# Rebalancing ScalarE, VectorE and GpSimd work: layer-1 query/key cast steps, the shared gating range, and pre-activations of the last layer-0 FFN tile

A Trainium2 kernel in raw Bass, reviewed for correctness before it was run.

## The reference

~~~python
import numpy as np
import jax
import jax.numpy as jnp
def _softmax(x, axis=-1):
    return jax.nn.softmax(x, axis=axis)
def _gelu(x):
    return jax.nn.gelu(x, approximate=True)
def _silu(x):
    return jax.nn.silu(x)
def _sigmoid(x):
    return jax.nn.sigmoid(x)
def _layernorm(x, axis=-1, eps=1e-05):
    m = jnp.mean(x, axis=axis, keepdims=True)
    v = jnp.var(x, axis=axis, keepdims=True)
    return (x - m) / jnp.sqrt(v + eps)
def _scatter_add(tgt, idx, src, axis=0):
    return tgt.at[idx].add(src)
def _segment_sum(src, seg, n):
    return jax.ops.segment_sum(src, seg, n)
kernel_name = 'mk_seq_postln_d2_jaxref_r8_c25c16'
def setup_inputs(seed: int=0):
    np.random.seed(seed)
    _w = jnp.asarray
    def _L0_attn_setup():
        import jax, jax.numpy as jnp
        import numpy as np
        BS, N_CTX, WIDTH, HEADS = (4, 256, 128, 16)
        HEAD_DIM = WIDTH // HEADS
        key = jax.random.key(seed)
        k1, k2, k3 = jax.random.split(key, 3)
        init_scale = 0.02
        return {'x': jax.random.normal(k1, (BS, N_CTX, WIDTH), dtype=jnp.float32), 'Wqkv': jax.random.normal(k2, (WIDTH, 3 * WIDTH), dtype=jnp.float32) * init_scale, 'bqkv': jnp.zeros((3 * WIDTH,), dtype=jnp.float32), 'Wproj': jax.random.normal(k3, (WIDTH, WIDTH), dtype=jnp.float32) * init_scale, 'bproj': jnp.zeros((WIDTH,), dtype=jnp.float32)}
    _L0_attn_in = _L0_attn_setup()
    def _L0_ffn_setup():
        import jax, jax.numpy as jnp
        import numpy as np
        D_MODEL = 128
        EXPANSION = 4
        D_HIDDEN = D_MODEL * EXPANSION
        NUM_STAGES = int(np.log2(D_HIDDEN))
        def butterfly(y, weights, dim):
            lead = y.shape[:-1]
            for stage in range(weights.shape[0]):
                s = 2 ** stage
                nb = dim // (2 * s)
                yr = y.reshape(*lead, nb, 2, s)
                a = yr[..., 0, :]
                b = yr[..., 1, :]
                w = weights[stage].reshape(nb, s, 2, 2)
                na = w[..., 0, 0] * a + w[..., 0, 1] * b
                nb2 = w[..., 1, 0] * a + w[..., 1, 1] * b
                y = jnp.stack([na, nb2], axis=-2).reshape(*lead, dim)
            return y
        key = jax.random.key(seed)
        ks = jax.random.split(key, 6)
        B, S = (4, 256)
        x = jax.random.normal(ks[0], (B, S, D_MODEL), jnp.float32)
        W_exp = jax.random.normal(ks[1], (D_MODEL, D_HIDDEN), jnp.float32) * 0.02
        b_exp = jnp.zeros((D_HIDDEN,), jnp.float32)
        up_weights = jax.random.normal(ks[2], (NUM_STAGES, D_HIDDEN // 2, 2, 2), jnp.float32) * 0.02
        up_bias = jnp.zeros((D_HIDDEN,), jnp.float32)
        down_weights = jax.random.normal(ks[3], (NUM_STAGES, D_HIDDEN // 2, 2, 2), jnp.float32) * 0.02
        W_con = jax.random.normal(ks[4], (D_HIDDEN, D_MODEL), jnp.float32) * 0.02
        b_con = jnp.zeros((D_MODEL,), jnp.float32)
        down_bias = jnp.zeros((D_MODEL,), jnp.float32)
        return dict(x=x, W_exp=W_exp, b_exp=b_exp, up_weights=up_weights, up_bias=up_bias, down_weights=down_weights, W_con=W_con, b_con=b_con, down_bias=down_bias)
    _L0_ffn_in = _L0_ffn_setup()
    def _L1_attn_setup():
        import jax, jax.numpy as jnp
        import numpy as np
        B, S, E = (4, 256, 128)
        H, KVH = (16, 4)
        D = E // H
        QL, KVL = (64, 32)
        ROPE_BASE = 10000.0
        def _rope(x):
            d = x.shape[-1]
            inv_freq = 1.0 / ROPE_BASE ** (jnp.arange(0, d, 2, dtype=jnp.float32) / d)
            t = jnp.arange(x.shape[1], dtype=jnp.float32)
            freqs = jnp.outer(t, inv_freq)
            cos = jnp.cos(freqs)[None, :, None, :].astype(x.dtype)
            sin = jnp.sin(freqs)[None, :, None, :].astype(x.dtype)
            x1, x2 = (x[..., ::2], x[..., 1::2])
            r1 = x1 * cos - x2 * sin
            r2 = x1 * sin + x2 * cos
            return jnp.stack([r1, r2], axis=-1).reshape(x.shape)
        key = jax.random.key(seed)
        ks = jax.random.split(key, 7)
        s = 0.02
        return {'x': jax.random.normal(ks[0], (B, S, E), dtype=jnp.float32), 'Wqa': jax.random.normal(ks[1], (E, QL), dtype=jnp.float32) * s, 'Wqb': jax.random.normal(ks[2], (QL, E), dtype=jnp.float32) * s, 'Wkva': jax.random.normal(ks[3], (E, KVL), dtype=jnp.float32) * s, 'Wkvb': jax.random.normal(ks[4], (KVL, KVH * D * 2), dtype=jnp.float32) * s, 'Wout': jax.random.normal(ks[5], (E, E), dtype=jnp.float32) * s, 'bout': jax.random.normal(ks[6], (E,), dtype=jnp.float32) * s}
    _L1_attn_in = _L1_attn_setup()
    def _L1_ffn_setup():
        import jax, jax.numpy as jnp
        import numpy as np
        DIM = 128
        HIDDEN = 384
        SCALE = 1.0 / 127.0
        def _dequant(w_int, dtype):
            return w_int.astype(dtype) * jnp.asarray(SCALE, dtype)
        key = jax.random.key(seed)
        k_x, k_g, k_u, k_d = jax.random.split(key, 4)
        x = jax.random.normal(k_x, (4, 256, DIM), dtype=jnp.float32)
        w_gate = jax.random.randint(k_g, (HIDDEN, DIM), -127, 128, dtype=jnp.int32)
        w_up = jax.random.randint(k_u, (HIDDEN, DIM), -127, 128, dtype=jnp.int32)
        w_down = jax.random.randint(k_d, (DIM, HIDDEN), -127, 128, dtype=jnp.int32)
        return {'x': x, 'w_gate': w_gate, 'w_up': w_up, 'w_down': w_down}
    _L1_ffn_in = _L1_ffn_setup()
    _d = {'L0_attn_x': _L0_attn_in['x'], 'L0_attn_Wqkv': _L0_attn_in['Wqkv'], 'L0_attn_bqkv': _L0_attn_in['bqkv'], 'L0_attn_Wproj': _L0_attn_in['Wproj'], 'L0_attn_bproj': _L0_attn_in['bproj'], 'L0_ffn_W_exp': _L0_ffn_in['W_exp'], 'L0_ffn_b_exp': _L0_ffn_in['b_exp'], 'L0_ffn_up_weights': _L0_ffn_in['up_weights'], 'L0_ffn_up_bias': _L0_ffn_in['up_bias'], 'L0_ffn_down_weights': _L0_ffn_in['down_weights'], 'L0_ffn_W_con': _L0_ffn_in['W_con'], 'L0_ffn_b_con': _L0_ffn_in['b_con'], 'L0_ffn_down_bias': _L0_ffn_in['down_bias'], 'L1_attn_Wqa': _L1_attn_in['Wqa'], 'L1_attn_Wqb': _L1_attn_in['Wqb'], 'L1_attn_Wkva': _L1_attn_in['Wkva'], 'L1_attn_Wkvb': _L1_attn_in['Wkvb'], 'L1_attn_Wout': _L1_attn_in['Wout'], 'L1_attn_bout': _L1_attn_in['bout'], 'L1_ffn_w_gate': _L1_ffn_in['w_gate'], 'L1_ffn_w_up': _L1_ffn_in['w_up'], 'L1_ffn_w_down': _L1_ffn_in['w_down']}
    _x0 = _d['L0_attn_x']
    _d['L0_attn_x'] = jax.random.normal(jax.random.fold_in(jax.random.key(seed), 1), (8, 256, 128), dtype=_x0.dtype)
    del _x0
    return _d
def reference(L0_attn_x, L0_attn_Wqkv, L0_attn_bqkv, L0_attn_Wproj, L0_attn_bproj, L0_ffn_W_exp, L0_ffn_b_exp, L0_ffn_up_weights, L0_ffn_up_bias, L0_ffn_down_weights, L0_ffn_W_con, L0_ffn_b_con, L0_ffn_down_bias, L1_attn_Wqa, L1_attn_Wqb, L1_attn_Wkva, L1_attn_Wkvb, L1_attn_Wout, L1_attn_bout, L1_ffn_w_gate, L1_ffn_w_up, L1_ffn_w_down):
    def _L0_attn_ref(x, Wqkv, bqkv, Wproj, bproj):
        import jax, jax.numpy as jnp
        import numpy as np
        BS, N_CTX, WIDTH, HEADS = (4, 256, 128, 16)
        HEAD_DIM = WIDTH // HEADS
        bs, n_ctx, width = x.shape
        heads = HEADS
        d = width // heads
        qkv = x @ Wqkv + bqkv
        qkv = qkv.reshape(bs, n_ctx, heads, 3 * d)
        q, k, v = jnp.split(qkv, 3, axis=-1)
        scale = 1.0 / jnp.sqrt(jnp.asarray(d, dtype=x.dtype))
        scores = jnp.einsum('bqhd,bkhd->bhqk', q, k) * scale
        attn = jax.nn.softmax(scores, axis=-1)
        out = jnp.einsum('bhqk,bkhd->bqhd', attn, v)
        out = out.reshape(bs, n_ctx, width)
        return out @ Wproj + bproj
    def _L0_ffn_ref(x, W_exp, b_exp, up_weights, up_bias, down_weights, W_con, b_con, down_bias):
        import jax, jax.numpy as jnp
        import numpy as np
        D_MODEL = 128
        EXPANSION = 4
        D_HIDDEN = D_MODEL * EXPANSION
        NUM_STAGES = int(np.log2(D_HIDDEN))
        def butterfly(y, weights, dim):
            lead = y.shape[:-1]
            for stage in range(weights.shape[0]):
                s = 2 ** stage
                nb = dim // (2 * s)
                yr = y.reshape(*lead, nb, 2, s)
                a = yr[..., 0, :]
                b = yr[..., 1, :]
                w = weights[stage].reshape(nb, s, 2, 2)
                na = w[..., 0, 0] * a + w[..., 0, 1] * b
                nb2 = w[..., 1, 0] * a + w[..., 1, 1] * b
                y = jnp.stack([na, nb2], axis=-2).reshape(*lead, dim)
            return y
        h = jnp.einsum('bsd,dh->bsh', x, W_exp) + b_exp
        h = butterfly(h, up_weights, D_HIDDEN)
        h = jax.nn.gelu(h + up_bias, approximate=False)
        h = butterfly(h, down_weights, D_HIDDEN)
        y = jnp.einsum('bsh,hd->bsd', h, W_con) + b_con
        return y + down_bias
    def _L1_attn_ref(x, Wqa, Wqb, Wkva, Wkvb, Wout, bout):
        import jax, jax.numpy as jnp
        import numpy as np
        B, S, E = (4, 256, 128)
        H, KVH = (16, 4)
        D = E // H
        QL, KVL = (64, 32)
        ROPE_BASE = 10000.0
        def _rope(x):
            d = x.shape[-1]
            inv_freq = 1.0 / ROPE_BASE ** (jnp.arange(0, d, 2, dtype=jnp.float32) / d)
            t = jnp.arange(x.shape[1], dtype=jnp.float32)
            freqs = jnp.outer(t, inv_freq)
            cos = jnp.cos(freqs)[None, :, None, :].astype(x.dtype)
            sin = jnp.sin(freqs)[None, :, None, :].astype(x.dtype)
            x1, x2 = (x[..., ::2], x[..., 1::2])
            r1 = x1 * cos - x2 * sin
            r2 = x1 * sin + x2 * cos
            return jnp.stack([r1, r2], axis=-1).reshape(x.shape)
        b, s, _ = x.shape
        scale = D ** (-0.5)
        q = (x @ Wqa @ Wqb).reshape(b, s, H, D)
        kv = (x @ Wkva @ Wkvb).reshape(b, s, KVH, D, 2)
        k, v = (kv[..., 0], kv[..., 1])
        q = _rope(q)
        k = _rope(k)
        g = H // KVH
        k = jnp.repeat(k, g, axis=2)
        v = jnp.repeat(v, g, axis=2)
        scores = jnp.einsum('bqhd,bkhd->bhqk', q, k) * scale
        causal = jnp.triu(jnp.ones((s, s), dtype=bool), k=1)
        scores = jnp.where(causal[None, None], -jnp.inf, scores)
        w = jax.nn.softmax(scores, axis=-1)
        out = jnp.einsum('bhqk,bkhd->bqhd', w, v).reshape(b, s, E)
        return out @ Wout + bout
    def _L1_ffn_ref(x, w_gate, w_up, w_down):
        import jax, jax.numpy as jnp
        import numpy as np
        DIM = 128
        HIDDEN = 384
        SCALE = 1.0 / 127.0
        def _dequant(w_int, dtype):
            return w_int.astype(dtype) * jnp.asarray(SCALE, dtype)
        wg = _dequant(w_gate, x.dtype)
        wu = _dequant(w_up, x.dtype)
        wd = _dequant(w_down, x.dtype)
        gate = jnp.einsum('bsd,hd->bsh', x, wg)
        up = jnp.einsum('bsd,hd->bsh', x, wu)
        h = jax.nn.silu(gate) * up
        return jnp.einsum('bsh,dh->bsd', h, wd)
    x = L0_attn_x
    x = _layernorm(x + _L0_attn_ref(x, L0_attn_Wqkv, L0_attn_bqkv, L0_attn_Wproj, L0_attn_bproj), axis=-1)
    x = _layernorm(x + _L0_ffn_ref(x, L0_ffn_W_exp, L0_ffn_b_exp, L0_ffn_up_weights, L0_ffn_up_bias, L0_ffn_down_weights, L0_ffn_W_con, L0_ffn_b_con, L0_ffn_down_bias), axis=-1)
    x = _layernorm(x + _L1_attn_ref(x, L1_attn_Wqa, L1_attn_Wqb, L1_attn_Wkva, L1_attn_Wkvb, L1_attn_Wout, L1_attn_bout), axis=-1)
    x = _layernorm(x + _L1_ffn_ref(x, L1_ffn_w_gate, L1_ffn_w_up, L1_ffn_w_down), axis=-1)
    return x
_drawn_inputs = setup_inputs
def setup_inputs(seed=0):
    import zlib
    import numpy as np
    out = dict(_drawn_inputs(seed))
    spreads = {'L0_attn_bqkv': (0.0, 0.1),
     'L0_attn_bproj': (0.0, 0.1),
     'L0_ffn_b_exp': (0.0, 0.1),
     'L0_ffn_up_bias': (0.0, 0.1),
     'L0_ffn_b_con': (0.0, 0.1),
     'L0_ffn_down_bias': (0.0, 0.1)}
    factors = {'L0_attn_Wqkv': 8.0,
     'L1_attn_Wqa': 8.0,
     'L1_attn_Wqb': 8.0,
     'L1_attn_Wkva': 8.0,
     'L1_attn_Wkvb': 8.0,
     'L1_attn_Wout': 8.0,
     'L1_attn_bout': 4.212}
    for name, (base, spread) in spreads.items():
        noise = np.random.default_rng([zlib.crc32(name.encode()), seed]).standard_normal(out[name].shape)
        drawn = base * np.exp(spread * noise) if base else spread * noise
        out[name] = jnp.asarray(drawn.astype(out[name].dtype))
    for name, factor in factors.items():
        out[name] = (out[name] * factor).astype(out[name].dtype)
    return out
~~~

## The kernel before

This version passed the check below.

Parts that the change does not touch are left out, as marked.

~~~python
import numpy as np
import concourse.bass as bass
from concourse import mybir
from contextlib import ExitStack
NB = 8
T = 256
W = 128
P = 128
H = 16
D = W // H
TOK = NB * T
NT = TOK // P
QT = T // P
HU = 512
HC = HU // P
LOW = 7
HS = 384
SC = HS // P
DEQUANT = float(np.float32(1.0 / 127.0))
QLORA, KVLORA, KVH = 64, 32, 4
FT = 512
NF = TOK // FT
FS = FT // P
EPS = 1e-5
SCALE = float(D) ** -0.5
MASKED = -1e30
BATCHES = 2 * NB
HEADS = BATCHES * H
QUADS = HEADS // 4
STRIPS, GROUPS, STRIP = 4, 4, 32
PARTS, SPREADS = 2, 6
QK_RING, V_RING, E_RING, LN_RING, BANKS = 2, 3, 4, 3, 8
VCOL, VPAD, BLOCK = 32, 264, 32
FAC = 2 ** (LOW + 1) - 2
QUAD, LEAD = 4, 12
AT_MT, HURRY = (-4, 4), BATCHES - 2
AT_QK, AT_QK1, AT_ROPE, AT_HIGH, AT_LOW, AT_SPREAD, AT_CAST = (-44, -36), -48, -36, -32, -28, -24, (-16, -12)
AT_UP0, AT_GELU, AT_DN0, AT_LN0, AT_XT0 = (52, 52, 56, 56), 60, (64, 68), 72, 76
FFN1 = {b: ((40, 40, 48), 64, 68) for b in range(NB, BATCHES)}
FFN1.update({BATCHES - 4: ((40, 40, 52), 60, 68), BATCHES - 3: ((40, 44, 52), 60, 64),
             BATCHES - 2: ((36, 40, 40), 52, 56), BATCHES - 1: ((32, 32, 32), 40, 44)})
SHARED = range(NB, BATCHES - 4)
LATE_GATES = {(BATCHES - 3, 2): HEADS + 4, (BATCHES - 2, 0): HEADS + 8, (BATCHES - 2, 1): HEADS + 12, (BATCHES - 2, 2): HEADS + 12}
BXU, BXD, TURN, JOIN, BV, XB_AT, WF_AT, LATE = (4, 8), 16, 36, 36, 4, 16, 40, 0
AT_XB, AT_XB0 = 36, 88
FINAL = HEADS + 36
STEPS = range(0, FINAL, QUAD)
def batch_at(g, offset, layers=(0, 1)):
    b, rest = divmod(g - offset, H)
    return b if rest == 0 and 0 <= b < BATCHES and b // NB in layers else None
def attention_at(g, offset):
    for b in range(BATCHES):
        if g == H * b + offset + (QUAD if NB <= b < HURRY else 0):
            return b
    return None
def turned_at(g):
    for b in range(BATCHES):
        late = b % 2 == 0 if b < NB else b < BATCHES - 1
        if g == H * b + (AT_LN if b == BATCHES - 1 else AT_XT + QUAD if late else AT_XT):
            return b
    return None
def products_at(g):
    for b in range(BATCHES):
        first = 8 if b < NB and b % 2 == 0 else 12
        if g == H * b + first:
            return 2 * b
    b = attention_at(g, 16)
    return None if b is None else 2 * b + 1
AT_NORM, AT_PROJ, AT_LN, AT_XT = 20, 24, 28, 32
def projected_at(g):
    if g == 0:
        return 2
    for b in range(3, BATCHES):
        if g == H * b + (AT_QK[b % 2] if b < NB else AT_QK1):
            return b
    return None
def values_at(g):
    for b in range(1, BATCHES):
        if g == H * b - (4 if b <= NB else 8):
            return b
    return None
def ups_at(g):
    return [(b, c) for b in FFN1 for c in range(SC) if g == H * b + FFN1[b][0][c]]
def ffn1_at(g, i):
    for b in FFN1:
        if g == H * b + FFN1[b][i]:
            return b
    return None
def shared(i):
    return i // SC + NB in SHARED
def half_at(g, offsets):
    for t in range(2):
        if (b := batch_at(g, offsets[t])) is not None:
            return 2 * b + t
    return None
def order_of(m):
    return QUAD * (m // QUAD) + (m + 2) % QUAD + 1
def tile_at(g, offset):
    n, rest = divmod(g - offset, 2 * H)
    return n if rest == 0 and 0 <= n < NF else None
def block_kernel(nc, x_nat, x_t, wfirst, bfirst, wqk0, wv0, bqk0, bv0, wproj, bproj, u0, d0, fac_u, fac_d, bfw, bup, bcon, bdown,
                 wqa_t, wqb, wkva_t, wkvb, wout, bout, rope_c, rope_s, wi_all, const, causal, out):
    F32, F32R, I32 = mybir.dt.float32, mybir.dt.float32r, mybir.dt.int32
    ALU = mybir.AluOpType
    ACT = mybir.ActivationFunctionType
    AX = mybir.AxisListType
    ctx = ExitStack()
    with ctx:
        def sb(name, shape, dt=F32):
            return ctx.enter_context(nc.sbuf_tensor(name, shape, dt))
        def sem(name):
            return ctx.enter_context(nc.semaphore(name))
# ... lines 113 to 164 left out
        QK = sb("QK", [P, QK_RING, GROUPS, 2, T], F32R)
        V = sb("V", [P, V_RING, 4, VPAD])
# ... lines 167 to 171 left out
        E = sb("E", [P, E_RING, 4, 2 * T])
# ... lines 173 to 177 left out
        NA, N0, N1, NL = [{"r": sb(f"r_{k}", [P, n, W]), "stats": sb(f"stats_{k}", [P, n, 6]), "mv": sb(f"mv_{k}", [P, n, 2]),
                       "ve": sb(f"ve_{k}", [P, n]), "nm": sb(f"nm_{k}", [P, n]), "rstd": sb(f"rstd_{k}", [P, n]),
                       "ln": sb(f"ln_{k}", [P, ring, n, W])}
                      for k, n, ring in (("a", QT, LN_RING), ("f", FS, 2), ("g", QT, 2), ("l", QT, 1))]
        hid0 = part(room_a, 0, [HC, FT])
        hid1 = sb("hid1", [P, 2, SC, T])
        th = sb("th", [P, 2, T])
        gated = part(room_c, 8 * T, [2, T])
        banks = [ctx.enter_context(nc.psum_tensor(f"bank{i}", [P, 512], F32)) for i in range(BANKS)]
        ld = {n: sem(f"ld_{n}") for n in ("x0", "x1", "x", "first", "groups", "qk", "v", "id", "bf", "up", "bv", "bvc", "xb", "proj", "l1", "next", "rope", "gate")}
        v_clean, half_ready = sem("v_clean"), sem("half_ready")
        bv_ready, bproj_ready, xb0_ready, bnext_ready = sem("bv_ready"), sem("bproj_ready"), sem("xb0_ready"), sem("bnext_ready")
        last_ready = sem("last_ready")
        bv_ps = sem("bv_ps")
        idle_ready, first_ps, first_out, first_keys = sem("idle_ready"), sem("first_ps"), sem("first_out"), sem("first_keys")
        path_ready = [sem(f"path_ready{i}") for i in range(2)]
        mid_ready = sem("mid_ready")
        bx_ps, bx_out, bd_ps, bd_out = sem("bx_ps"), sem("bx_out"), sem("bd_ps"), sem("bd_out")
        up_ready, wup_ps, wup_ready, bhid_ready = sem("up_ready"), sem("wup_ps"), sem("wup_ready"), sem("bhid_ready")
        wl1_ps, wl1_ready, wf_ready = sem("wl1_ps"), sem("wl1_ready"), sem("wf_ready")
        pool_chain, dve_chain, act_chain = sem("pool_chain"), sem("dve_chain"), sem("act_chain")
        A = {n: sem(f"a_{n}") for n in (
            "qk_ps", "qk_out", "y_out", "rotated", "high_ready", "low_ready", "qk_ready", "v_ps", "v_ready", "sm_ps", "max_done", "mx_ready", "mt_ps", "mt_ready",
            "st_ps", "exp_done", "masked", "pv_ps", "turned", "rec_ready", "at_ready", "att_ready", "proj_ps",
            "res_done", "var_ready", "ln_ready", "xt_ps", "xt_ready", "xb_ready")}
        F0 = {n: sem(f"f0_{n}") for n in (
            "up_ps", "pre_ready", "hid_ready", "down_ps", "res_done", "var_ready", "ln_ready", "xt_ps", "xt_ready", "xb_ready")}
        F1 = {n: sem(f"f1_{n}") for n in (
            "up_ps", "th_ready", "gated", "product", "hid_ready", "down_ps", "res_done", "var_ready", "ln_ready")}
        spread_in = sem("spread_in")
        const_ready, mxp_clean = sem("const_ready"), sem("mxp_clean")
        swapped = [sem(f"swapped{i}") for i in range(2)]
        stored = [sem(f"stored{i}") for i in range(2)]
        def hidden_done(i):
            return (F1["product"], i + 1) if shared(i) else (F1["hid_ready"], i + 1 - SC * len(SHARED))
        def gate_done(i):
            return (F1["gated"], i + 1) if shared(i) else hidden_done(i)
        g_bank = {}
        block = ctx.enter_context(nc.Block())
        def over_partitions(vec):
            return vec.rearrange("(a n) -> a n", a=1).broadcast_to([P, W])
        def layer(b):
            return b // NB
        def place(m):
            b, h = divmod(m, H)
            return b, h // STRIPS, h % STRIPS
        @block.sync
        def _(sp):
            sp.dma_start(xt[:, 0:T], x_t[:, 0:T]).then_inc(ld["x0"], 16)
            sp.dma_start(wqk_sb[:, :, :], wqk0).then_inc(ld["qk"], 16)
            sp.dma_start(bqk_sb[:, :], bqk0).then_inc(ld["qk"], 16)
            sp.dma_start(xt[:, T:2 * T], x_t[:, T:2 * T]).then_inc(ld["x1"], 16)
            sp.dma_start(const_sb[:, :, :], const).then_inc(ld["id"], 16)
            sp.dma_start(xt[:, 2 * T:TOK], x_t[:, 2 * T:TOK]).then_inc(ld["x"], 16)
            sp.dma_start(wv_sb[:, :], wv0).then_inc(ld["v"], 16)
# ... lines 233 to 257 left out
            for g in STEPS:
# ... lines 259 to 270 left out
                if (b := ffn1_at(g - QUAD, 2)) is not None:
                    i = b - NB
                    sp.wait_ge(F1["ln_ready"], i + 1)
                    done = N1["ln"][:, i % 2, :, :] if b < BATCHES - 1 else NL["ln"][:, 0, :, :]
                    sp.dma_start(out[:, i * QT:(i + 1) * QT, :], done).then_inc(stored[i % 2], 16)
# ... lines 276 to 278 left out
        def _(pe):
            last_reader = {}
            claimed = [0]
            def take(i, task, semaphore, value):
# ... lines 283 to 286 left out
                return banks[i]
            def claim(task, semaphore, value, g=0):
                i = claimed[0]
                claimed[0] += 1
# ... lines 291 to 414 left out
            def project(b, bank):
# ... lines 416 to 421 left out
                elif b % 2 == 0:
                    pe.wait_ge(F0["xt_ready"], (b - NB) // 2 + 1)
                    if b == NB:
                        pe.wait_ge(wl1_ready, 1)
# ... lines 426 to 437 left out
            def turn_tokens(b, g):
                bank = claim(("xt", b), A["xt_ready"], b + 1, g)
                pe.wait_ge(A["ln_ready"], b + 1)
                for q in range(QT):
                    ins = nc.tensor.transpose(bank[:, q * P:(q + 1) * P], NA["ln"][:, b % LN_RING, q, :], id32[:, :])
                ins.then_inc(A["xt_ps"], 1)
            def project_out(b, g):
                bank = claim(("proj", b), A["res_done"], b + 1, g)
# ... lines 446 to 471 left out
            for g in STEPS:
                at = QUAD * (g // QUAD % 2)
                claimed[0] = 0 if g <= HEADS else claimed[0]
                if g + LEAD < HEADS:
                    step_scores(g, at)
                elif g < HEADS:
                    last_scores(g)
                if (b := projected_at(g)) is not None:
                    semaphore, value = (A["qk_out"], 2 * b) if layer(b) == 0 else (A["y_out"], b - NB + 1)
                    project(b, claim(("qk", b), semaphore, value, g))
                if (b := turned_at(g)) is not None and b < BATCHES - 1:
                    turn_tokens(b, g)
                if attention_at(g, AT_PROJ) == BATCHES - 1:
                    project_out(BATCHES - 1, g)
                if (n := tile_at(g, AT_XT0)) is not None:
                    bank = claim(("xt0", n), F0["xt_ready"], n + 1, g)
                    pe.wait_ge(F0["ln_ready"], n + 1)
                    for s in range(FS):
                        ins = nc.tensor.transpose(bank[:, s * P:(s + 1) * P], N0["ln"][:, n % 2, s, :], id32[:, :])
                    ins.then_inc(F0["xt_ps"], 1)
                for c in range(HC):
                    if (n := tile_at(g, AT_UP0[c])) is not None:
                        bank = claim(("up0", n, c), F0["pre_ready"], HC * n + c + 1, g)
                        if c == 0:
                            pe.wait_ge(A["xt_ready"], 2 * (n + 1))
                            if n == 0:
                                pe.wait_ge(wup_ready, 1)
                        nc.tensor.matmul(bank[:, :], wup[:, c * P:(c + 1) * P], xt[:, n * FT:(n + 1) * FT],
                                         start=True, stop=True).then_inc(F0["up_ps"], 1)
                for b, c in ups_at(g):
                    i = b - NB
                    bank = claim(("up1", i, c), *gate_done(SC * i + c), g)
                    if c == 0:
                        pe.wait_ge(A["xt_ready"], b + 1)
                        if i == 0:
                            pe.wait_ge(wf_ready, 2)
                    for s in range(2):
                        ins = nc.tensor.matmul(bank[:, s * T:(s + 1) * T], wf[:, s, c * P:(c + 1) * P],
                                               xt[:, i * T:(i + 1) * T], start=True, stop=True)
                    ins.then_inc(F1["up_ps"], 1)
                if (b := ffn1_at(g, 1)) is not None:
                    i = b - NB
                    bank = claim(("dn1", i), F1["res_done"], i + 1, g)
                    pe.wait_ge(*hidden_done(SC * i + SC - (2 if b == BATCHES - 1 else 1)))
                    for q in range(QT):
                        for c in range(SC):
                            if q == 0 and c == SC - 1 and b == BATCHES - 1:
                                pe.wait_ge(*hidden_done(SC * i + SC - 1))
                            ins = nc.tensor.matmul(bank[:, q * W:(q + 1) * W], hid1[:, i % 2, c, q * P:(q + 1) * P],
                                                   wf[:, 2, c * W:(c + 1) * W], start=(c == 0), stop=(c == SC - 1))
                    ins.then_inc(F1["down_ps"], 1)
                if turned_at(g) == BATCHES - 1:
                    turn_tokens(BATCHES - 1, g)
# ... lines 525 to 551 left out
                for half_tile in range(2):
                    if (n := tile_at(g, AT_DN0[half_tile])) is not None:
                        bank = claim(("dn0", n, half_tile), F0["res_done"], 2 * n + half_tile + 1, g)
                        if half_tile == 0:
                            pe.wait_ge(F0["hid_ready"], n + 1)
                            if n == 0:
                                pe.wait_ge(bd_out, 1)
                        for i in range(2):
                            for c in range(HC):
                                s = 2 * half_tile + i
                                ins = nc.tensor.matmul(bank[:, i * W:(i + 1) * W], hid0[:, c, s * P:(s + 1) * P], down[:, c, :],
                                                       start=(c == 0), stop=(c == HC - 1))
                        ins.then_inc(F0["down_ps"], 1)
                if g == BV:
                    bank = claim("bv", bproj_ready, 1, g)
# ... lines 567 to 597 left out
        def _(act):
# ... lines 599 to 610 left out
            def copy_maxima(n):
                act.wait_ge(A["mt_ps"], n + 1)
                if n >= 2:
                    act.wait_ge(A["st_ps"], 8 * (n - 1))
                act.activation(mt[:, n % 2, :], g_bank["mt", n][:, 0:T], ACT.Copy).then_inc(A["mt_ready"], 1)
            def copy_projection(b):
                act.wait_ge(A["qk_ps"], b)
# ... lines 618 to 638 left out
            def copy_values(b):
# ... lines 640 to 644 left out
                values = V[:, b % V_RING, :, 0:256].rearrange("p x (s c) -> p x s c", c=VCOL)[:, :, :, 0:D]
                act.activation(values, g_bank["v", b][:, 0:T].rearrange("p (x s d) -> p x s d", x=4, d=D), ACT.Copy)\
                    .then_inc(A["v_ready"], 1)
            copy_group(0)
            copy_projection(1)
            high_parts(1)
            copy_group(1)
            copy_group(2)
            act.wait_ge(ld["id"], 16)
            act.activation(const_r[:, :, :], const_sb[:, :, :], ACT.Copy).then_inc(const_ready, 1)
            copy_group(3)
            copy_values(0)
            copy_maxima(0)
            for g in STEPS:
                for m in range(g, min(g + QUAD, HEADS)):
                    a, j = divmod(m, QUAD)
                    act.wait_ge(A["st_ps"], m + 1)
                    if a >= E_RING:
                        act.wait_ge(A["pv_ps"], (a - E_RING) // 2 + 1)
                    n = 2 * T if layer(m // H) == 0 else T + P
                    act.activation(E[:, a % E_RING, j, 0:n], g_bank["exp", m][:, 0:n], ACT.Exp, scale=SCALE)\
                        .then_inc(A["exp_done"], 1)
                if (n := half_at(g, AT_CAST)) is not None and layer(n // 2) == 1:
                    b, t = divmod(n, 2)
                    act.wait_ge(spread_in, 16 * SPREADS * b)
                    act.wait_ge(A["st_ps"], H * (b - QK_RING) + 8 * (t + 1))
                    act.activation(QK[:, b % QK_RING, 2 * t:2 * t + 2, :, :], spread_qk[:, 2 * t:2 * t + 2, :, :], ACT.Copy).then_inc(A["qk_ready"], 1)
                if (b := projected_at(g)) is not None:
                    copy_projection(b)
                if (b := turned_at(g)) is not None:
                    act.wait_ge(A["xt_ps"], b + 1)
                    x0 = (b % NB) * T
                    act.activation(xt[:, x0:x0 + T], g_bank["xt", b][:, 0:T], ACT.Copy).then_inc(A["xt_ready"], 1)
                if (n := tile_at(g, AT_XT0)) is not None:
                    act.wait_ge(F0["xt_ps"], n + 1)
                    act.activation(xt[:, n * FT:(n + 1) * FT], g_bank["xt0", n][:, :], ACT.Copy).then_inc(F0["xt_ready"], 1)
                for c in range(HC):
                    if (n := tile_at(g, AT_UP0[c])) is not None:
                        if n == 0 and c == 0:
                            act.wait_ge(bhid_ready, 1)
                        if n and c == 0:
                            act.wait_ge(F0["down_ps"], 2 * n)
                        act.wait_ge(F0["up_ps"], HC * n + c + 1)
                        act.activation(hid0[:, c, :], g_bank["up0", n, c][:, :], ACT.Identity, bias=bhid[:, c:c + 1]).then_inc(F0["pre_ready"], 1)
                for b, c in ups_at(g):
                    i = SC * (b - NB) + c
                    act.wait_ge(F1["up_ps"], i + 1)
                    if shared(i):
                        if c == 0 and b >= NB + 2:
                            act.wait_ge(F1["down_ps"], b - NB - 1)
                        act.activation(hid1[:, b % 2, c, :], g_bank["up1", b - NB, c][:, T:2 * T], ACT.Copy)
                    if i >= 2:
                        act.wait_ge(*gate_done(i - 2))
                    act.activation(th[:, i % 2, :], g_bank["up1", b - NB, c][:, 0:T], ACT.Tanh, scale=0.5)\
                        .then_inc(F1["th_ready"], 1)
                if (b := values_at(g)) is not None:
                    copy_values(b)
                if (n := half_at(g, AT_MT)):
                    copy_maxima(n)
                if (b := projected_at(g)) is not None and layer(b) == 0:
                    high_parts(b)
                if (b := batch_at(g, AT_HIGH, (1,))) is not None:
                    high_parts(b)
                if (n := tile_at(g, AT_GELU)) is not None:
                    act.wait_ge(F0["pre_ready"], HC * (n + 1))
                    act.activation(hid0[:, :, :], hid0[:, :, :], ACT.Gelu).then_inc(F0["hid_ready"], 1)
                if g == JOIN:
                    act.wait_ge(wl1_ps, 1)
                    act.activation(wl1[:, :, :], g_bank["join"][:, 0:3 * W].rearrange("p (s w) -> p s w", s=3), ACT.Copy)\
                        .then_inc(wl1_ready, 1)
                for i in range(2):
                    if g == BXU[i]:
                        act.wait_ge(bx_ps, i + 1)
                        act.activation(up[0][:, 2 * i:2 * i + 2, :],
                                       g_bank["bxu", i][:, 0:2 * (W + 1)].rearrange("p (c w) -> p c w", c=2), ACT.Copy).then_inc(bx_out, 1)
                if g == BXD:
                    act.wait_ge(bd_ps, 1)
                    act.activation(down[:, :, :], g_bank["bxd"][:, :].rearrange("p (c w) -> p c w", c=HC), ACT.Copy).then_inc(bd_out, 1)
                if g == TURN:
                    act.wait_ge(wup_ps, 1)
                    act.activation(wup[:, :], g_bank["turn"][:, :], ACT.Copy).then_inc(wup_ready, 1)
        @block.vector
        def _(dve):
            links = [0]
            def link(ins):
                links[0] += 1
                ins.then_inc(dve_chain, 1)
                dve.wait_ge(dve_chain, links[0])
            def statistics(N, first, n, var_ready):
                for s in range(first, first + n):
                    ins = nc.vector.bn_stats(N["stats"][:, s, :], N["r"][:, s, :])
                link(ins)
                for s in range(first, first + n):
                    ins = nc.vector.bn_aggr(N["mv"][:, s, :], N["stats"][:, s, :])
                ins.then_inc(var_ready, 1)
            nc.vector.memset(idle[:, :], 0.0).then_inc(idle_ready, 1)
            def normalise_last(N, parity, ln_ready):
                for s in range(QT):
                    ins = nc.vector.tensor_scalar(N["ln"][:, parity, s, :], N["r"][:, s, :], N["mv"][:, s, 0:1],
                                                  N["rstd"][:, s:s + 1], ALU.subtract, ALU.mult)
                ins.then_inc(ln_ready, 1)
            nc.vector.memset(V[:, :, :, :], 0.0).then_inc(v_clean, 1)
            dve.wait_ge(v_clean, 1)
            for e in range(2):
# ... lines 749 to 772 left out
            def part_maxima(n):
# ... lines 774 to 780 left out
                link(nc.vector.tensor_copy(high, found))
                nc.vector.tensor_tensor(low, found, high.bitcast(F32), ALU.subtract).then_inc(A["mx_ready"], 1)
            def gate(b, c):
                i = SC * (b - NB) + c
# ... lines 785 to 794 left out
                if c == 0 and b >= NB + 2:
                    dve.wait_ge(F1["down_ps"], b - NB - 1)
                nc.vector.tensor_tensor(hid1[:, b % 2, c, :], bank[:, T:2 * T], gated[:, i % 2, :], ALU.mult)\
                    .then_inc(F1["hid_ready"], 1)
            def step_statistics(g):
                if (b := attention_at(g, AT_PROJ)) is not None:
                    dve.wait_ge(A["res_done"], b + 1)
                    statistics(NA, 0, QT, A["var_ready"])
                for half_tile in range(2):
                    if (n := tile_at(g, AT_DN0[half_tile])) is not None:
                        i = 2 * n + half_tile
                        dve.wait_ge(F0["res_done"], i + 1)
                        statistics(N0, 2 * half_tile, 2, F0["var_ready"])
            dve.wait_ge(first_ps, 1)
            dve.wait_ge(ld["first"], 32)
            nc.vector.tensor_scalar(whole[:, 0, 1, :], g_bank["keys"][:, T:2 * T], bfirst_sb[:, 0, 1:2], None, ALU.add)\
                .then_inc(first_keys, 1)
            for m in range(LEAD):
                maximum(m // QUAD * QUAD + (m + 2) % QUAD)
                if m % 8 == 7:
                    part_maxima(m // 8)
            for g in STEPS:
                for m in (g + LEAD + 2, g + LEAD + 3):
                    if g + LEAD < HEADS:
                        maximum(m)
                if g <= NB * H:
                    step_statistics(g - QUAD)
                for m in (g + LEAD, g + LEAD + 1):
                    if g + LEAD < HEADS:
                        maximum(m)
                if g + LEAD < HEADS and (g + LEAD) % 8 == QUAD:
                    part_maxima((g + LEAD) // 8)
                if g == H * (BATCHES - 1) + AT_LN:
                    b = BATCHES - 1
                    dve.wait_ge(last_ready, 1)
                    dve.wait_ge(A["xt_ps"], b - LN_RING + 1)
                    dve.wait_ge(F1["res_done"], b - NB - LN_RING + 1)
                    normalise_last(NA, b % LN_RING, A["ln_ready"])
                for b, c in ups_at(g):
                    if (b, c) not in LATE_GATES:
                        gate(b, c)
                if (b := ffn1_at(g, 1)) is not None:
                    i = b - NB
                    dve.wait_ge(F1["down_ps"], i + 1)
                    dve.wait_ge(A["ln_ready"], b + 1)
                    if i and b < BATCHES - 1:
                        dve.wait_ge(F1["ln_ready"], i)
                    nc.vector.tensor_tensor((N1 if b < BATCHES - 1 else NL)["r"][:, :, :], g_bank["dn1", i][:, 0:T].rearrange("p (q w) -> p q w", q=QT),
                                            NA["ln"][:, b % LN_RING, :, :], ALU.add).then_inc(F1["res_done"], 1)
                if (b := attention_at(g, AT_PROJ)) is not None:
                    dve.wait_ge(A["proj_ps"], b + 1)
                    if layer(b) == 0 and b % 2 == 0:
                        dve.wait_ge(xb0_ready, b // 2 + 1)
                    if layer(b) == 1 and b % 2 == 0:
                        dve.wait_ge(F0["xb_ready"], (b - NB) // 2 + 1)
                    if b:
                        dve.wait_ge(A["ln_ready"], b)
                    x0 = QT * (b % NB)
                    nc.vector.tensor_tensor(NA["r"][:, :, :], g_bank["proj", b][:, 0:T].rearrange("p (q w) -> p q w", q=QT),
                                            xb[:, x0:x0 + QT, :], ALU.add).then_inc(A["res_done"], 1)
                if (n := products_at(g)) is not None:
                    b, t = divmod(n, 2)
                    dve.wait_ge(A["pv_ps"], n + 1)
                    if b:
                        dve.wait_ge(A["at_ready"], b)
                    nc.vector.transpose(turned[:, t, :], g_bank["pv", n][:, 0:T]).then_inc(A["turned"], 1)
                for half_tile in range(2):
                    if (n := tile_at(g, AT_DN0[half_tile])) is not None:
                        i = 2 * n + half_tile
                        dve.wait_ge(F0["down_ps"], i + 1)
                        dve.wait_ge(A["xb_ready"], 2 * (n + 1))
                        if n:
                            dve.wait_ge(F0["ln_ready"], n)
                        part = slice(2 * half_tile, 2 * half_tile + 2)
                        nc.vector.tensor_tensor(N0["r"][:, part, :], g_bank["dn0", n, half_tile][:, 0:T].rearrange("p (s w) -> p s w", s=2),
                                                xb[:, 2 * i:2 * i + 2, :], ALU.add).then_inc(F0["res_done"], 1)
                if (b := attention_at(g, AT_NORM)) is not None:
                    dve.wait_ge(A["at_ready"], b + 1)
# ... lines 873 to 876 left out
                if (b := attention_at(g, 16)) is not None:
# ... lines 878 to 880 left out
                    found = turned[:, :, :].rearrange("p t (x c) -> p (t x) c", c=BLOCK)
                    nc.vector.reciprocal(rec[:, :, :], found[:, :, 2 * D:2 * D + 2]).then_inc(A["rec_ready"], 1)
                if (b := ffn1_at(g, 1)) is not None:
                    i = b - NB
                    dve.wait_ge(F1["res_done"], i + 1)
                    statistics(N1 if b < BATCHES - 1 else NL, 0, QT, F1["var_ready"])
                    if b == BATCHES - 1:
# ... lines 888 to 897 left out
                if g == BV - QUAD:
                    dve.wait_ge(ld["id"], 16)
                    dve.wait_ge(ld["bvc"], 16)
                    nc.vector.tensor_scalar(bv_all[:, :], id32[:, :], 0.0, bv_sb[:, 0:1], ALU.mult, ALU.add).then_inc(bv_ready, 1)
                if g == BV:
                    dve.wait_ge(bv_ps, 1)
                    nc.vector.tensor_tensor(bproj_sb[:, :], g_bank["bv"][:, 0:W], bproj_sb[:, :], ALU.add).then_inc(bproj_ready, 1)
        @block.gpsimd
        def _(pool):
# ... lines 907 to 911 left out
            def inverse(N, n):
                link(nc.gpsimd.tensor_scalar(N["ve"][:, :], N["mv"][:, :, 1], 1.0, EPS, ALU.mult, ALU.add))
                return nc.gpsimd.tensor_tensor(N["rstd"][:, :], N["ve"][:, :], half[:, 0:n], ALU.pow)
            def normalise(N, n, parity, ln_ready):
                nc.gpsimd.tensor_scalar(N["nm"][:, :], N["mv"][:, :, 0], -1.0, 0.0, ALU.mult, ALU.add)
                link(inverse(N, n))
                for s in range(n):
                    ins = nc.gpsimd.tensor_scalar(N["ln"][:, parity, s, :], N["r"][:, s, :], N["nm"][:, s:s + 1],
                                                  N["rstd"][:, s:s + 1], ALU.add, ALU.mult)
                ins.then_inc(ln_ready, 1)
            def paths(i):
                for s in range(1, LOW):
# ... lines 924 to 954 left out
            for g in STEPS:
# ... lines 956 to 977 left out
                if g == H * (BATCHES - 1) + AT_LN:
                    pool.wait_ge(A["var_ready"], BATCHES)
                    inverse(NA, QT).then_inc(last_ready, 1)
                if (b := ffn1_at(g, 2)) is not None and b >= HURRY:
                    pool.wait_ge(F1["var_ready"], b - NB + 1)
                    inverse(N1 if b < BATCHES - 1 else NL, QT).then_inc(last_ready, 1)
                for b, c in ups_at(g - QUAD):
# ... lines 985 to 989 left out
                if (b := attention_at(g, AT_LN)) is not None and b < BATCHES - 1:
                    if b == 0:
                        pool.wait_ge(half_ready, 1)
                    pool.wait_ge(A["var_ready"], b + 1)
                    if b >= LN_RING:
                        pool.wait_ge(A["xt_ps"], b - LN_RING + 1)
                    if b >= NB + LN_RING:
                        pool.wait_ge(F1["res_done"], b - NB - LN_RING + 1)
                    normalise(NA, QT, b % LN_RING, A["ln_ready"])
                if (b := batch_at(g, AT_XB, (0,))) is not None:
                    pool.wait_ge(A["ln_ready"], b + 1)
                    dst, src = xb[:, QT * b:QT * (b + 1), :], NA["ln"][:, b % LN_RING, :, :]
                    if b == 0:
                        pool.wait_ge(bnext_ready, 1)
                    nc.gpsimd.tensor_tensor(dst, src, bcon_sb[:, :].unsqueeze(1).broadcast_to([P, QT, W]), ALU.add)\
                        .then_inc(A["xb_ready"], 1)
                if (n := tile_at(g, AT_LN0)) is not None:
                    pool.wait_ge(F0["var_ready"], 2 * (n + 1))
                    if n >= 2:
                        pool.wait_ge(F0["xt_ps"], n - 1)
                    normalise(N0, FS, n % 2, F0["ln_ready"])
                if (n := tile_at(g, AT_XB0)) is not None:
                    pool.wait_ge(F0["ln_ready"], n + 1)
                    nc.gpsimd.tensor_tensor(xb[:, FS * n:FS * (n + 1), :], N0["ln"][:, n % 2, :, :],
                                            bout_sb[:, :].unsqueeze(1).broadcast_to([P, FS, W]), ALU.add).then_inc(F0["xb_ready"], 1)
                if (b := ffn1_at(g, 2)) is not None and b < HURRY:
                    i = b - NB
                    pool.wait_ge(F1["var_ready"], i + 1)
                    if i >= 2:
                        pool.wait_ge(stored[i % 2], 16 * (i // 2))
                    normalise(N1, QT, i % 2, F1["ln_ready"])
                if (b := batch_at(g, AT_ROPE, (1,))) is not None:
# ... lines 1022 to 1026 left out
                    link(nc.gpsimd.tensor_tensor(rs[:, :, :], rs[:, :, :], ropes_sb[:, :, :], ALU.mult))
                    nc.gpsimd.tensor_tensor(qk[:, :, :], ry[:, :, :], rs[:, :, :], ALU.add).then_inc(A["rotated"], 1)
                if (b := batch_at(g, AT_LOW)) is not None and b > 1:
                    low_parts(b)
                if (n := tile_at(g, XB_AT)) is not None:
# ... lines 1032 to 1034 left out
                    rows = xb[:, FS * n:FS * (n + 1), :]
                    nc.gpsimd.tensor_tensor(rows, rows, bproj_sb[:, :].unsqueeze(1).broadcast_to([P, FS, W]), ALU.add).then_inc(xb0_ready, 1)
                    if n == 0:
                        pool.wait_ge(ld["next"], 64)
                        nc.gpsimd.tensor_tensor(bcon_sb[:, :], bcon_sb[:, :], bdown_sb[:, :], ALU.add).then_inc(bnext_ready, 1)
                if g == BXD - 3 * QUAD:
                    pool.wait_ge(ld["bf"], 64)
# ... lines 1042 to 1051 left out
                if g == BXD + 2 * QUAD:
                    pool.wait_ge(up_ready, 1)
                    mix(up[1][:, :, :], up[0][:, :, :], 0, 1, W + 1, up_ready)
                    pool.wait_ge(up_ready, 2)
                    nc.gpsimd.tensor_tensor(bhid[:, :], up[0][:, :, W], bup_sb[:, :], ALU.add).then_inc(bhid_ready, 1)
                if g == WF_AT:
                    pool.wait_ge(ld["gate"], 16)
# ... lines 1059 to 1144 left out
_ORDER = ["x_nat", "x_t", "wfirst", "bfirst", "wqk0", "wv0", "bqk0", "bv0", "wproj", "bproj", "u0", "d0", "fac_u", "fac_d", "bfw", "bup", "bcon",
          "bdown", "wqa_t", "wqb", "wkva_t", "wkvb", "wout", "bout", "rope_c", "rope_s", "wi_all", "const", "causal"]
def kernel(**inputs):
# ... lines 1148 to 1152 left out
    args = [nc.dram_tensor(k, v.shape, mybir.dt.from_np(v.dtype), kind="ExternalInput").ap() for k, v in arrays.items()]
    out = nc.dram_tensor("out", (P, NT, W), mybir.dt.float32, kind="ExternalOutput").ap()
# ... lines 1155 to 1158 left out
~~~

## The change

The change moves work off ScalarE and VectorE where each is busy. The layer-1 casts of the spread query/key parts run one step earlier (`AT_CAST1`). One more batch joins the gating path that VectorE shares with ScalarE and GpSimd. For the last layer-0 FFN tile, VectorE evacuates and biases hidden chunks 0 and 2 while ScalarE keeps 1 and 3, with a new semaphore `pre_vector` and a helper `pre_done` giving the semaphore and count for each chunk.

~~~diff
--- before.py
+++ after.py
@@ -33,14 +33,14 @@
 VCOL, VPAD, BLOCK = 32, 264, 32
 FAC = 2 ** (LOW + 1) - 2
 QUAD, LEAD = 4, 12
 AT_MT, HURRY = (-4, 4), BATCHES - 2
-AT_QK, AT_QK1, AT_ROPE, AT_HIGH, AT_LOW, AT_SPREAD, AT_CAST = (-44, -36), -48, -36, -32, -28, -24, (-16, -12)
+AT_QK, AT_QK1, AT_ROPE, AT_HIGH, AT_LOW, AT_SPREAD, AT_CAST, AT_CAST1 = (-44, -36), -48, -36, -32, -28, -24, (-16, -12), (-20, -16)
 AT_UP0, AT_GELU, AT_DN0, AT_LN0, AT_XT0 = (52, 52, 56, 56), 60, (64, 68), 72, 76
 FFN1 = {b: ((40, 40, 48), 64, 68) for b in range(NB, BATCHES)}
 FFN1.update({BATCHES - 4: ((40, 40, 52), 60, 68), BATCHES - 3: ((40, 44, 52), 60, 64),
              BATCHES - 2: ((36, 40, 40), 52, 56), BATCHES - 1: ((32, 32, 32), 40, 44)})
-SHARED = range(NB, BATCHES - 4)
+SHARED = range(NB, BATCHES - 3)
 LATE_GATES = {(BATCHES - 3, 2): HEADS + 4, (BATCHES - 2, 0): HEADS + 8, (BATCHES - 2, 1): HEADS + 12, (BATCHES - 2, 2): HEADS + 12}
 BXU, BXD, TURN, JOIN, BV, XB_AT, WF_AT, LATE = (4, 8), 16, 36, 36, 4, 16, 40, 0
 AT_XB, AT_XB0 = 36, 88
 FINAL = HEADS + 36
@@ -87,8 +87,10 @@
             return b
     return None
 def shared(i):
     return i // SC + NB in SHARED
+def by_vector(n, c):
+    return n == NF - 1 and c % 2 == 0
 def half_at(g, offsets):
     for t in range(2):
         if (b := batch_at(g, offsets[t])) is not None:
             return 2 * b + t
@@ -200,15 +202,19 @@
             "qk_ps", "qk_out", "y_out", "rotated", "high_ready", "low_ready", "qk_ready", "v_ps", "v_ready", "sm_ps", "max_done", "mx_ready", "mt_ps", "mt_ready",
             "st_ps", "exp_done", "masked", "pv_ps", "turned", "rec_ready", "at_ready", "att_ready", "proj_ps",
             "res_done", "var_ready", "ln_ready", "xt_ps", "xt_ready", "xb_ready")}
         F0 = {n: sem(f"f0_{n}") for n in (
-            "up_ps", "pre_ready", "hid_ready", "down_ps", "res_done", "var_ready", "ln_ready", "xt_ps", "xt_ready", "xb_ready")}
+            "up_ps", "pre_ready", "pre_vector", "hid_ready", "down_ps", "res_done", "var_ready", "ln_ready", "xt_ps", "xt_ready", "xb_ready")}
         F1 = {n: sem(f"f1_{n}") for n in (
             "up_ps", "th_ready", "gated", "product", "hid_ready", "down_ps", "res_done", "var_ready", "ln_ready")}
         spread_in = sem("spread_in")
         const_ready, mxp_clean = sem("const_ready"), sem("mxp_clean")
         swapped = [sem(f"swapped{i}") for i in range(2)]
         stored = [sem(f"stored{i}") for i in range(2)]
+        def pre_done(n, c):
+            if by_vector(n, c):
+                return F0["pre_vector"], c // 2 + 1
+            return F0["pre_ready"], HC * n + (c // 2 + 1 if n == NF - 1 else c + 1)
         def hidden_done(i):
             return (F1["product"], i + 1) if shared(i) else (F1["hid_ready"], i + 1 - SC * len(SHARED))
         def gate_done(i):
             return (F1["gated"], i + 1) if shared(i) else hidden_done(i)
@@ -490,9 +496,9 @@
                         ins = nc.tensor.transpose(bank[:, s * P:(s + 1) * P], N0["ln"][:, n % 2, s, :], id32[:, :])
                     ins.then_inc(F0["xt_ps"], 1)
                 for c in range(HC):
                     if (n := tile_at(g, AT_UP0[c])) is not None:
-                        bank = claim(("up0", n, c), F0["pre_ready"], HC * n + c + 1, g)
+                        bank = claim(("up0", n, c), *pre_done(n, c), g)
                         if c == 0:
                             pe.wait_ge(A["xt_ready"], 2 * (n + 1))
                             if n == 0:
                                 pe.wait_ge(wup_ready, 1)
@@ -663,9 +669,9 @@
                         act.wait_ge(A["pv_ps"], (a - E_RING) // 2 + 1)
                     n = 2 * T if layer(m // H) == 0 else T + P
                     act.activation(E[:, a % E_RING, j, 0:n], g_bank["exp", m][:, 0:n], ACT.Exp, scale=SCALE)\
                         .then_inc(A["exp_done"], 1)
-                if (n := half_at(g, AT_CAST)) is not None and layer(n // 2) == 1:
+                if (n := half_at(g, AT_CAST1)) is not None and layer(n // 2) == 1:
                     b, t = divmod(n, 2)
                     act.wait_ge(spread_in, 16 * SPREADS * b)
                     act.wait_ge(A["st_ps"], H * (b - QK_RING) + 8 * (t + 1))
                     act.activation(QK[:, b % QK_RING, 2 * t:2 * t + 2, :, :], spread_qk[:, 2 * t:2 * t + 2, :, :], ACT.Copy).then_inc(A["qk_ready"], 1)
@@ -678,12 +684,12 @@
                 if (n := tile_at(g, AT_XT0)) is not None:
                     act.wait_ge(F0["xt_ps"], n + 1)
                     act.activation(xt[:, n * FT:(n + 1) * FT], g_bank["xt0", n][:, :], ACT.Copy).then_inc(F0["xt_ready"], 1)
                 for c in range(HC):
-                    if (n := tile_at(g, AT_UP0[c])) is not None:
+                    if (n := tile_at(g, AT_UP0[c])) is not None and not by_vector(n, c):
                         if n == 0 and c == 0:
                             act.wait_ge(bhid_ready, 1)
-                        if n and c == 0:
+                        if n and (c == 0 or by_vector(n, c - 1)):
                             act.wait_ge(F0["down_ps"], 2 * n)
                         act.wait_ge(F0["up_ps"], HC * n + c + 1)
                         act.activation(hid0[:, c, :], g_bank["up0", n, c][:, :], ACT.Identity, bias=bhid[:, c:c + 1]).then_inc(F0["pre_ready"], 1)
                 for b, c in ups_at(g):
@@ -705,9 +711,11 @@
                     high_parts(b)
                 if (b := batch_at(g, AT_HIGH, (1,))) is not None:
                     high_parts(b)
                 if (n := tile_at(g, AT_GELU)) is not None:
-                    act.wait_ge(F0["pre_ready"], HC * (n + 1))
+                    act.wait_ge(*pre_done(n, HC - 1))
+                    if by_vector(n, HC - 2):
+                        act.wait_ge(*pre_done(n, HC - 2))
                     act.activation(hid0[:, :, :], hid0[:, :, :], ACT.Gelu).then_inc(F0["hid_ready"], 1)
                 if g == JOIN:
                     act.wait_ge(wl1_ps, 1)
                     act.activation(wl1[:, :, :], g_bank["join"][:, 0:3 * W].rearrange("p (s w) -> p s w", s=3), ACT.Copy)\
@@ -829,8 +837,15 @@
                     dve.wait_ge(last_ready, 1)
                     dve.wait_ge(A["xt_ps"], b - LN_RING + 1)
                     dve.wait_ge(F1["res_done"], b - NB - LN_RING + 1)
                     normalise_last(NA, b % LN_RING, A["ln_ready"])
+                for c in range(HC):
+                    if (n := tile_at(g, AT_UP0[c])) is not None and by_vector(n, c):
+                        if c == 0:
+                            dve.wait_ge(F0["down_ps"], 2 * n)
+                        dve.wait_ge(F0["up_ps"], HC * n + c + 1)
+                        nc.vector.tensor_scalar(hid0[:, c, :], g_bank["up0", n, c][:, :], bhid[:, c:c + 1], None, ALU.add)\
+                            .then_inc(F0["pre_vector"], 1)
                 for b, c in ups_at(g):
                     if (b, c) not in LATE_GATES:
                         gate(b, c)
                 if (b := ffn1_at(g, 1)) is not None:
~~~

## The check

The check is the build for the chip, then a run in the instruction-level simulator with its race detector on. The run must end, and the outputs must be finite and agree with the reference within bounds. The ways it can end:

A. it passes
B. a data race: two accesses to the same memory (SBUF, PSUM or DRAM) that nothing orders, a PSUM bank conflict among them
C. a semaphore race: a wait that different increments can meet, or an increment or clear that is not ordered with a wait and can change what the wait sees
D. deadlock or hang: instructions wait on each other for ever, whether the build finds the cycle, the simulator stops, or the run times out
E. NaN or inf turns up in an output or on the way
F. wrong values: finite, but they differ from the reference by more than the check allows
G. a read of memory that was never written or still holds another tile's data, or an access out of bounds
H. the build refuses the kernel: no space, an operand or instruction that the hardware rules do not allow, or a check of the builder such as low-precision accumulation
I. the chip stops the program with an error

## The review, before the run

**Split pre-activations (n = 3).**
- `by_vector` holds for c = 0 and 2. `pre_done` gives `pre_vector` 1 and 2 for these, and `pre_ready` 13 and 14 for c = 1 and 3. Tiles 0 to 2 leave `pre_ready` at 12, so ScalarE's two remaining increments reach exactly 14. Each semaphore has one incrementing engine.
- The PE claim uses `*pre_done(n, c)`, so each bank's next taker waits for the engine that really reads it.
- GELU waits `pre_done(3, 3)` = 14 and, because `by_vector(n, HC - 2)` holds, `pre_vector` 2. All four chunks are covered. For n < 3 the first wait is 4n+4, as before.
- Reuse of `hid0`: VectorE waits `F0["down_ps"], 2 * n` = 6 at c = 0, and c = 2 follows in order. ScalarE skips c = 0, but `by_vector(n, c - 1)` makes it wait at c = 1. Tile 2's matmul reads and its in-place GELU therefore come first.
- `bhid`: VectorE never waits on `bhid_ready`. The order is transitive: GpSimd increments `bhid_ready`, ScalarE waits on it at tile 0, its GELU feeds `hid_ready`, PE waits on that, and VectorE waits on `down_ps` 6. Closed.
- Operand form: PSUM input, a [P,1] SBUF scalar, `None`, `ALU.add`. This matches the existing `whole[:, 0, 1, :]` instruction.
- Cycle check at step 148: VectorE's new wait for `up_ps` 13 comes after all of that step's `maximum` calls. PE's up-projection needs `xt_ready` 8 (ScalarE, step 144) and a free bank. The bank's reader should be a maximum or exp of this step or an earlier reader. Step 152 is alike, with `up_ps` 15. GELU runs at 156.

**Shared range now 8..12.**
- Batch 12 is i = 12..14. Its ups run at steps 232, 232 and 244, so GpSimd multiplies at 236 and 248, and the down matmul at 252 waits `product` 15.
- The non-shared count starts at i = 15 with `i + 1 - 15` = 1, matching VectorE's first remaining `hid_ready`.
- `hid1[:, 0]`: ScalarE waits `down_ps` 3 (batch 10, step 224) before its copy at 232. Batch 13 waits `down_ps` 4, which itself follows `product` 12.
- `th` ring: i = 15 and 16 wait `gated` 14 and 15, and i = 17 waits `hid_ready` 1. Sound.
- No batch-12 chunk is in `LATE_GATES`.
- Doubtful place: VectorE writes `gated[:, 1]` for i = 15 after GpSimd read that slot for i = 13, and slot 0 for i = 16 after i = 14. The wait is in the part of `gate` left out. The old transition at i = 12 after i = 10 needed the same protection, and the visible helpers all go through `shared(i)`. If so, i = 16 at step 252 needs `product` 15 from GpSimd step 248, which is no cycle.

**Earlier casts.**
- Batch b is cast at 16b-20 and 16b-16. The `st_ps` waits are 16b-24 and 16b-16. The exps in those steps have already waited for 16b-16 and 16b-12, so the waits cannot block, and batch b-2's readers are finished.
- `spread_in` needs the spread DMA. By the offsets it issues at 16b-24, after low parts at 16b-28 and high parts at 16b-32. These producers precede the cast, so ScalarE may stall but nothing closes a loop.
- Overwriting `spread_qk` must already wait for both casts of b-1, which also orders `qk_ready` at the layer change. PE first needs these groups around step 16b-12.

**Rest.** There is one extra semaphore and no new SBUF or PSUM. The arithmetic is the same fp32 add and product.

The least trusted place is the hidden ring wait inside `gate`. A hidden leftover wait on `pre_ready` 16 comes next.

A 88%, B 4%, C 1%, D 4%, E 0.5%, F 1%, G 0.5%, H 0.7%, I 0.3%.

Forecast: A

## The result

The version passed the check.

## An earlier try

An earlier version of this change read memory that it had not written, or went out of bounds:

~~~text
RuntimeError: Attempt to read data for sbuf tensor QK (id: 50) accessed memory that's uninitialized
~~~

From that version to this one:

~~~diff
--- before.py
+++ after.py
@@ -28,19 +28,19 @@
 HEADS = BATCHES * H
 QUADS = HEADS // 4
 STRIPS, GROUPS, STRIP = 4, 4, 32
 PARTS, SPREADS = 2, 6
 QK_RING, V_RING, E_RING, LN_RING, BANKS = 2, 3, 4, 3, 8
 VCOL, VPAD, BLOCK = 32, 264, 32
 FAC = 2 ** (LOW + 1) - 2
 QUAD, LEAD = 4, 12
 AT_MT, HURRY = (-4, 4), BATCHES - 2
-AT_QK, AT_QK1, AT_ROPE, AT_HIGH, AT_LOW, AT_SPREAD, AT_CAST = (-44, -36), -48, -36, -32, -28, -24, (-20, -16)
+AT_QK, AT_QK1, AT_ROPE, AT_HIGH, AT_LOW, AT_SPREAD, AT_CAST, AT_CAST1 = (-44, -36), -48, -36, -32, -28, -24, (-16, -12), (-20, -16)
 AT_UP0, AT_GELU, AT_DN0, AT_LN0, AT_XT0 = (52, 52, 56, 56), 60, (64, 68), 72, 76
 FFN1 = {b: ((40, 40, 48), 64, 68) for b in range(NB, BATCHES)}
 FFN1.update({BATCHES - 4: ((40, 40, 52), 60, 68), BATCHES - 3: ((40, 44, 52), 60, 64),
              BATCHES - 2: ((36, 40, 40), 52, 56), BATCHES - 1: ((32, 32, 32), 40, 44)})
 SHARED = range(NB, BATCHES - 3)
 LATE_GATES = {(BATCHES - 3, 2): HEADS + 4, (BATCHES - 2, 0): HEADS + 8, (BATCHES - 2, 1): HEADS + 12, (BATCHES - 2, 2): HEADS + 12}
 BXU, BXD, TURN, JOIN, BV, XB_AT, WF_AT, LATE = (4, 8), 16, 36, 36, 4, 16, 40, 0
 AT_XB, AT_XB0 = 36, 88
 FINAL = HEADS + 36
@@ -664,19 +664,19 @@
             for g in STEPS:
                 for m in range(g, min(g + QUAD, HEADS)):
                     a, j = divmod(m, QUAD)
                     act.wait_ge(A["st_ps"], m + 1)
                     if a >= E_RING:
                         act.wait_ge(A["pv_ps"], (a - E_RING) // 2 + 1)
                     n = 2 * T if layer(m // H) == 0 else T + P
                     act.activation(E[:, a % E_RING, j, 0:n], g_bank["exp", m][:, 0:n], ACT.Exp, scale=SCALE)\
                         .then_inc(A["exp_done"], 1)
-                if (n := half_at(g, AT_CAST)) is not None and layer(n // 2) == 1:
+                if (n := half_at(g, AT_CAST1)) is not None and layer(n // 2) == 1:
                     b, t = divmod(n, 2)
                     act.wait_ge(spread_in, 16 * SPREADS * b)
                     act.wait_ge(A["st_ps"], H * (b - QK_RING) + 8 * (t + 1))
                     act.activation(QK[:, b % QK_RING, 2 * t:2 * t + 2, :, :], spread_qk[:, 2 * t:2 * t + 2, :, :], ACT.Copy).then_inc(A["qk_ready"], 1)
                 if (b := projected_at(g)) is not None:
                     copy_projection(b)
                 if (b := turned_at(g)) is not None:
                     act.wait_ge(A["xt_ps"], b + 1)
                     x0 = (b % NB) * T
~~~

## Which parts matter

Each of these was run through the same check:

- the change without its part at lines 709 to 833 (from `act.wait_ge(F0["pre_ready"], HC * (n + 1))`) of the kernel before: deadlocked ("DeadlockException: Deadlock detected! / simulate(): machine quiescent with 12 timeline(s) still parked — deadlock: /   core 0 I-2186: parked on SemWait { wait: SyncWait { sync_type: semaphore, id: 178, ant_name: Some("f0_pre_vector"), wait_mode: sem_ge_imm, wait_value: Some(1), wait_reg: None }, receive_overhead_ns: 12 }")

## Why

**Pre-activations of the last layer-0 FFN tile.** `tile_at` puts tile n = 3 at g = 96 + offset. Chunks 0 and 1 therefore run at step 148, chunks 2 and 3 at 152, and GELU at 156. `by_vector` gives chunks 0 and 2 to VectorE.

ScalarE has raised `pre_ready` to 12 over tiles 0 to 2 and adds two more, so it ends at 14. `pre_done(3, 1)` is 13, `pre_done(3, 3)` is 14, and the vector chunks are `pre_vector` 1 and 2. Three kinds of wait moved with the split:

- The bank claim, `claim(("up0", n, c), *pre_done(n, c), g)`, must name the engine that reads that bank.
- GELU must wait for both engines: `act.wait_ge(*pre_done(n, HC - 1))`, then `act.wait_ge(*pre_done(n, HC - 2))`.
- Reuse of `hid0` is guarded by `down_ps` 6 on both engines. VectorE waits at c = 0. ScalarE no longer runs c = 0, so `or by_vector(n, c - 1)` makes it wait at c = 1. With the old `if n and c == 0`, ScalarE's wait would have vanished for this tile (not run).

The run with lines 709 to 833 left out shows the counting. It drops VectorE's instruction and restores GELU's old wait, but keeps the claims and the ScalarE skip. `pre_vector` then has waiters and no incrementer, and the printed park is `f0_pre_vector` at 1. Chunk 0's claim comes at step 148, so a later taker of its bank needs that value. GELU's old wait for 16 at step 156 could not be met at 14 either. Only one of the 12 parked timelines is printed, so the run does not say which stopped first.

**Bias read.** No printed VectorE line waits on `bhid_ready`. ScalarE waits on it at tile 0, and its GELU precedes `hid_ready`, PE's down product and `down_ps` 6, which VectorE waits for. The race detector raised nothing.

**Earlier casts.** The earlier try moved `AT_CAST` itself to (-20, -16) and read uninitialised bytes of `QK`. In both versions ScalarE's layer-1 casts run at those offsets, so what failed is another user of `AT_CAST`, in lines left out.

Counting shows what such a user would do for batch 1. At (-16, -12) its halves fall at steps 0 and 4. At (-20, -16) they fall at -4 and 0, and `STEPS` starts at 0, so the first half would never be issued. `AT_CAST1` avoids this: the earliest layer-1 batch, 8, is cast at steps 108 and 112. That the missing half is the byte range read is inferred; the error names only `QK`.

For layer 1, the waits are `st_ps` 16b-24 and 16b-16. The exps of the same steps have already waited for 16b-16 and 16b-12, so the earlier cast cannot stall on them.

**Shared range 8 to 12.** Batch 12 owns i = 12 to 14, with ups at 232, 232 and 244 and multiplies at 236 and 248. Its down product at 252 waits for `product` 15. `hidden_done` restarts at i = 15 with `hid_ready` 1, because it subtracts `SC * len(SHARED)`. A fixed offset of 12 would have asked for 4 there (not run).

The evidence does not isolate the shared range. The wait inside `gate` that guards `gated` is in left-out lines; that it is enough rests on the clean pass.

## On a chip

The PSUM page of the Trainium skill says that two engines on the same bank and quadrant at once raise an error, reads included. The changed tile now has VectorE and ScalarE draining different claimed banks in one step, and the detector found no unordered pair, but no chip run is shown, so timing and any gain from the rebalancing remain open.

## The review in hindsight

The forecast of A was right. The step that decided it was counting `pre_ready` to exactly 14 and `pre_vector` to 2, and checking that the claim and GELU used the new counts; the run with a part left out deadlocked, and the one wait it printed is on `f0_pre_vector`.

One question was left unasked. Under "Earlier casts" the review followed only layer-1 batches, the ones that this change moves, and did not ask why a second constant, `AT_CAST1`, was needed beside `AT_CAST`. Putting b = 1 into `half_at` with offset -20 gives step -4, which `STEPS` never reaches. That is the likely fault of the earlier try; the step can be counted from the printed helpers, though the user of `AT_CAST` that would hit it is in lines left out. This version leaves `AT_CAST` as it was, so "may stall but nothing closes a loop" stands without that check.

The review placed least trust in the ring wait inside `gate`. No run isolates that place, though the clean pass argues against a fault there.

## What to carry to other kernels

When a schedule offset moves, put the first batch that uses it into the formula and check that the step still exists. A step before the loop's start drops the work silently, and a constant used by two layers can be safe for one and not the other. When work is split between engines, list every wait on the old semaphore (bank claims and the consumer) and recount its final value; also check that the buffer-reuse guard still stands before the first instruction each engine still runs. A waiter left without its incrementer shows up as a deadlock.
